# A change to a kernel

A Trainium2 kernel in raw Bass. Each change is traced through the code before it is run; then its result is given, and at the end why.

## The inputs

From the reference program:

~~~python
kernel_name = 'mk_adj_resnorm_d4_adj_r2_1140b7'
~~~

The reference program's inputs, by name, type and shape:

~~~text
x: float32 [64, 128, 128]
adj: float32 [128, 128]
L0_gnn_W: float32 [128, 384]
L1_gnn_W: float32 [3, 128, 128]
L1_gnn_bias: float32 [128]
L2_gnn_W1: float32 [256, 128]
L2_gnn_b1: float32 [256]
L2_gnn_g1: float32 [256]
L2_gnn_be1: float32 [256]
L2_gnn_W2: float32 [128, 256]
L2_gnn_b2: float32 [128]
L2_gnn_g2: float32 [128]
L2_gnn_be2: float32 [128]
L3_gnn_Wg0: float32 [128, 128]
L3_gnn_bg0: float32 [128]
L3_gnn_Wg1: float32 [128, 128]
L3_gnn_bg1: float32 [128]
L3_gnn_Wih: float32 [4, 512, 128]
L3_gnn_Whh: float32 [4, 512, 128]
L3_gnn_bih: float32 [4, 512]
L3_gnn_bhh: float32 [4, 512]
~~~

## The kernel

This version passes the check below. Parts that the changes do not touch are left out, as marked.

~~~python
from contextlib import ExitStack
import concourse.bass as bass
from concourse import mybir
F32 = mybir.dt.float32
F32R = mybir.dt.float32r
ALU = mybir.AluOpType
ACT = mybir.ActivationFunctionType
AX_X = mybir.AxisListType.X
B, N, D = 64, 128, 128
HEADS = 4
HD = D // HEADS
VW = HD + 2
GB = 4
G = B // GB
T = GB * N
TOKENS = B * N
HID = 2
STEPS = 4
GATES = 4
EPS = 1e-5
WORK_A = 16664
WORK_B = 2 * HID * T
WORK_C = 5760
MASKED = -1.0e30
def ds(start, size):
    return bass.ds(start, size)
def need(eng, sem, value):
    if isinstance(value, int) and value <= 0:
        return
    eng.wait_ge(sem, value)
class Turn:
    def __init__(self, m, c, peeled):
        self.m, self.c, self.peeled = m, c, peeled
    def group(self, lag):
        return self.m * 2 + (self.c - lag)
    def half(self, lag):
        return self.m + (self.c - lag) // 2
    def par(self, lag):
        return (self.c - lag) % 2
    def has(self, lag, count=G):
        return not self.peeled or 0 <= self.c - lag < count
def turns(eng, body, first, steady, steady_end, last):
    for c in range(first, steady):
        body(Turn(0, c, True))
    with eng.Fori(0, (steady_end - steady) // 2) as m:
        for u in range(2):
            body(Turn(m, steady + u, False))
    for c in range(steady_end, last):
        body(Turn(0, c, True))
def build(nc, io):
    with ExitStack() as ctx:
        def sb(name, shape, dt=F32, side=None, scope=ctx):
            return scope.enter_context(nc.sbuf_tensor(name, shape, dt, side=side))
        def sem(name):
            return ctx.enter_context(nc.semaphore(name))
        bank = [ctx.enter_context(nc.psum_tensor(f"bank{i}", [128, 512], F32)) for i in range(8)]
# ... lines 57 to 73 left out
        ident = sb("ident", [128, 128])
# ... lines 75 to 95 left out
        def carve(*shape):
            n = 1
            for s in shape:
                n *= s
            a = work[:, spot[0]:spot[0] + n]
            spot[0] += n
            assert spot[0] <= work.shape[1], spot
            if len(shape) == 2:
                a = a.rearrange("p (a b) -> p a b", b=shape[1])
            elif len(shape) == 3:
                a = a.rearrange("p (a b c) -> p a b c", b=shape[1], c=shape[2])
            return a
        xt_in = carve(2, T)
        xg = carve(2, T)
        q_all = carve(T)
        q_head = carve(2, HEADS, T)
        k_t = carve(2, T)
        v_one = carve(2, GB, HEADS * VW)
        scores = carve(2, HEADS * N)
        neg_max = carve(2, HEADS)
        probs = carve(2, HEADS * N)
        probs_t = carve(2, HEADS * N)
        recip = carve(HEADS)
        attn = carve(2, T)
        x1 = carve(2, T)
        agg3 = carve(2, 3 * N)
        s1 = carve(T)
        x2 = carve(T)
        agg_t = carve(T)
        ln_st = carve(2, GB, 6)
        ln_mv = carve(2, GB, 2)
        ln_rs = carve(2, GB)
        def halves(name, shape):
            return [sb(f"{name}_{part}", shape, F32R, side="right", scope=work_a) for part in ("hi", "lo")]
        xt_hi, xt_lo = halves("xt", [D, 2, T])
        x1_hi, x1_lo = halves("x1", [N, 2, T])
        agg_hi, agg_lo = halves("agg", [D, T])
        wqk_hi, wqk_lo = halves("wqk", [D, 2 * D])
        w1t_hi, w1t_lo = halves("w1t", [D, HID * 128])
        adj3_hi, adj3_lo = halves("adj3", [N, 3 * N])
        xt_hi_done, xt_lo_done, x1_hi_done, x1_lo_done, g_lo, qk_split, late_split = map(sem, (
            "xt_hi_done", "xt_lo_done", "x1_hi_done", "x1_lo_done", "g_lo", "qk_split", "late_split"))
        xt_ld = [sem(f"xt_ld{i}") for i in range(2)]
        xg_ld = [sem(f"xg_ld{i}") for i in range(2)]
        qh_ld = [sem(f"qh_ld{i}") for i in range(2)]
        bufs_set = sem("bufs_set")
        adj_loaded, wqkv_loaded, rows_loaded, w_l1_loaded, mlp1_loaded, rest_loaded = map(sem, (
            "adj_loaded", "wqkv_loaded", "rows_loaded", "w_l1_loaded", "mlp1_loaded", "rest_loaded"))
        REST_LOADS = 4
# ... lines 145 to 147 left out
        with nc.Block() as block:
            @block.sync
            def _(sp):
                sp.dma_start(adj[:], io["adj"]).then_inc(adj_loaded, 16)
                sp.dma_start(adjt[:], io["adjt"]).then_inc(adj_loaded, 16)
                sp.dma_start(wqkv[:], io["wqkv"]).then_inc(wqkv_loaded, 16)
                sp.dma_start(xt_in[:, 0, :], io["xt"][:, 0:T]).then_inc(xt_ld[0], 16)
                sp.dma_start(rows[:], io["rows"]).then_inc(rows_loaded, 16)
                sp.dma_start(xt_in[:, 1, :], io["xt"][:, T:2 * T]).then_inc(xt_ld[1], 16)
                for g in range(2):
                    sp.dma_start(xg[:, g, :], io["x"][:, g * T:(g + 1) * T]).then_inc(xg_ld[g], 16)
                sp.dma_start(w_l1[:], io["w_l1"]).then_inc(w_l1_loaded, 16)
                for tile, name in ((w1t, "w1t"), (bn1p, "bn1p")):
                    sp.dma_start(tile[:], io[name]).then_inc(mlp1_loaded, 16)
                for tile, name in ((w2t, "w2t"), (bn2p, "bn2p"), (wg, "wg"), (lstm_b, "lstm_b")):
                    sp.dma_start(tile[:], io[name]).then_inc(rest_loaded, 16)
            @block.gpsimd
            def _(pool):
                pool.memset(ident[:], 0.0).then_inc(pool_setup, 1)
                pool.memset(ones_row[:], 1.0).then_inc(pool_setup, 1)
                pool.memset(neg_half_wide[:], -0.5).then_inc(pool_setup, 1)
                pool.memset(eps_wide[:], EPS).then_inc(pool_setup, 1)
                pool.memset(zero_wide[:], 0.0).then_inc(pool_setup, 1)
                pool.wait_ge(pool_setup, 5)
                pool.affine_select(out=ident[:], in_=ident[:], compare_op=ALU.not_equal, fill=1.0, base=0,
                                   pattern=[[-1, N]], channel_multiplier=1).then_inc(pool_setup, 1)
                pool.memset(q_head[:, 1].rearrange("p h t -> p (h t)"), 0.0).then_inc(bufs_set, 1)
                pool.wait_ge(adj_loaded, 32)
                pool.affine_select(out=adj_split_t[:, 0, :], in_=adjt[:], compare_op=ALU.is_equal, fill=0.0,
                                   base=0, pattern=[[-1, N]], channel_multiplier=1).then_inc(pool_setup, 1)
                pool.affine_select(out=adj_split_t[:, 1, :], in_=adjt[:], compare_op=ALU.is_gt, fill=0.0,
                                   base=0, pattern=[[-1, N]], channel_multiplier=1).then_inc(pool_setup, 1)
                pool.affine_select(out=adj_split_t[:, 2, :], in_=adjt[:], compare_op=ALU.is_gt, fill=0.0,
                                   base=0, pattern=[[1, N]], channel_multiplier=-1).then_inc(pool_setup, 1)
                pool.wait_ge(dve_setup, 8)
                pool.tensor_tensor(degs[:, 5:6], degs[:, 4:5], neg_half[:, 0:1], ALU.pow).then_inc(pool_setup, 1)
            @block.vector
            def _(dve):
                dve.memset(q_head[:, 0].rearrange("p h t -> p (h t)"), 0.0).then_inc(bufs_set, 1)
                dve.memset(v_one.rearrange("p a b v -> p (a b v)"), 1.0).then_inc(bufs_set, 1)
                dve.wait_ge(adj_loaded, 32)
                dve.tensor_scalar(mask[:], adj[:], 0.0, MASKED, ALU.is_equal, ALU.mult).then_inc(dve_setup, 1)
# ... lines 190 to 210 left out
                dve.wait_ge(pe_setup, 2)
                dve.tensor_copy(row_bias[:], bank[1][:, 0:3 * D].rearrange("p (a d) -> p a d", a=3)) \
                   .then_inc(dve_setup, 1)
            @block.tensor
            def _(pe):
                pe.wait_ge(dve_setup, 9)
                pe.wait_ge(pool_setup, 6)
                pe.transpose(bank[0][:, 0:N], anorm[:], ident[:]).then_inc(pe_setup, 1)
                pe.wait_ge(rows_loaded, 16)
                pe.matmul(bank[1][:, 0:3 * D], ones_row[:], rows[:].rearrange("p a d -> p (a d)"),
                          start=True, stop=True).then_inc(pe_setup, 1)
        X, P, A, L, Y, H, S = -2, -1, 0, 1, 2, 3, 4
        q_mm, k_mm, v_mm = sem("q_mm"), sem("k_mm"), sem("v_mm")
        q_out, k_out, v_out = sem("q_out"), sem("k_out"), sem("v_out")
        score_mm, score_max, exp_done = sem("score_mm"), sem("score_max"), sem("exp_done")
        pt_mm, pt_out = sem("pt_mm"), sem("pt_out")
# ... lines 227 to 230 left out
        s1_done, st1, mv1, ve1, rs1, x2_done, x2_kept = (
            sem("s1_done"), sem("st1"), sem("mv1"), sem("ve1"), sem("rs1"), sem("x2_done"), sem("x2_kept"))
        g_hi = sem("g_hi")
        g_mm, g_out, h_mm, h_out, h_stat = sem("g_mm"), sem("g_out"), sem("h_mm"), sem("h_out"), sem("h_stat")
        R0, R1, S0, S1, PTB, OB, YB, ZB = bank
        with nc.Block() as block:
            @block.sync
            def _(sp):
                def load_xt(par, group):
                    sp.dma_start(xt_in[:, par, :], io["xt"][:, ds(group * T, T)]).then_inc(xt_ld[par], 16)
                def load_xg(par, group):
                    sp.dma_start(xg[:, par, :], io["x"][:, ds(group * T, T)]).then_inc(xg_ld[par], 16)
                def turn(t):
                    if t.has(P):
                        sp.wait_ge(bufs_set, 3)
                        need(sp, q_out, t.group(P) + 1)
                        need(sp, score_mm, (t.group(P) - 1) * GB)
                        for h in range(HEADS):
                            sp.dma_start(q_head[HD * h:HD * (h + 1), t.par(P), h, :],
                                         q_all[HD * h:HD * (h + 1), :]).then_inc(qh_ld[t.par(P)], 16)
                        if not t.peeled or t.c - P + 2 < G:
                            need(sp, v_mm, t.group(P) + 1)
                            load_xt(t.par(P), t.group(P) + 2)
                    if t.has(L) and (not t.peeled or t.c - L + 2 < G):
                        need(sp, s0_done, t.group(L) + 1)
                        load_xg(t.par(L), t.group(L) + 2)
                turns(sp, turn, -1, 3, G - 3, G + 1)
            @block.tensor
            def _(pe):
                pe.wait_ge(wqkv_loaded, 16)
                pe.wait_ge(qk_split, 2)
                def split_product(out, weights, data):
                    for k, (w, x) in enumerate(((0, 0), (1, 0), (0, 1))):
                        mm = pe.matmul(out, weights[w], data[x], start=(k == 0), stop=(k == 2))
                    return mm
                def aggregate(t, j):
                    if t.peeled and t.c == Y and j == 0:
                        pe.wait_ge(late_split, 4)
                    if j % 2 == 0:
                        need(pe, x1_lo_done, t.group(Y) * 2 + (j // 2 + 1))
                    need(pe, y_out, t.group(Y) * GB + j)
                    split_product(YB[:, 0:3 * N],
                                  [part[:, t.par(Y), j * D:(j + 1) * D] for part in (x1_hi, x1_lo)],
                                  (adj3_hi[:], adj3_lo[:])).then_inc(y_mm, 1)
                def turn(t):
                    for j in range(GB):
                        s = t.group(A) * GB + j
                        if t.has(A):
                            if j == 0:
                                need(pe, qh_ld[t.par(A)], (t.half(A) + 1) * 16 * HEADS)
                                need(pe, k_out, t.group(A) + 1)
                            need(pe, score_max, s - 1)
                            out = (S0, S1)[j % 2]
                            for h in range(HEADS):
                                mm = pe.matmul(out[:, h * N:(h + 1) * N], q_head[:, t.par(A), h, j * N:(j + 1) * N],
                                               k_t[:, t.par(A), j * N:(j + 1) * N], start=True, stop=True)
                            mm.then_inc(score_mm, 1)
                        if t.has(Y) and j >= 1:
                            aggregate(t, j)
                        lag = A if j >= 1 else L
                        if t.has(lag):
                            need(pe, exp_done, s)
                            need(pe, pt_out, s - 1)
                            for h in range(HEADS):
                                mm = pe.transpose(PTB[:, h * N:(h + 1) * N],
                                                  probs[:, (j + 1) % 2, h * N:(h + 1) * N], ident[:])
                            mm.then_inc(pt_mm, 1)
                        if t.has(Y) and j == 0:
                            aggregate(t, j)
                        if t.has(P):
                            par = t.par(P)
                            if j == 0:
                                need(pe, xt_lo_done, t.group(P) + 1)
                                need(pe, v_out, t.group(P))
                                need(pe, h_out, (t.group(P) - 4) * HID)
                                split_product(R0[:], (wqk_hi[:, 0:D], wqk_lo[:, 0:D]),
                                              (xt_hi[:, par, :], xt_lo[:, par, :])).then_inc(q_mm, 1)
                            if j == 1:
                                need(pe, k_out, t.group(P))
                                need(pe, h_out, (t.group(P) - 4) * HID)
                                split_product(R1[:], (wqk_hi[:, D:2 * D], wqk_lo[:, D:2 * D]),
                                              (xt_hi[:, par, :], xt_lo[:, par, :])).then_inc(k_mm, 1)
                            if j == 2:
                                need(pe, q_out, t.group(P) + 1)
                                for b in range(GB):
                                    mm = pe.matmul(R0[:, b * D:(b + 1) * D], xt_in[:, par, b * N:(b + 1) * N],
                                                   wqkv[:, 2 * D:3 * D], start=True, stop=True)
                                mm.then_inc(v_mm, 1)
                        lag = A if j >= 2 else L
                        if t.has(lag):
# ... lines 321 to 328 left out
                        if t.has(H) and j == 2:
                            need(pe, x2_done, t.group(H) + 1)
                            need(pe, h_out, t.group(H) * HID)
                            if t.has(P):
                                need(pe, k_out, t.group(P) + 1)
                            for b in range(GB):
                                mm = pe.matmul(R1[:, b * N:(b + 1) * N], x2[:, b * D:(b + 1) * D],
                                               ahat_t[:], start=True, stop=True)
                            mm.then_inc(g_mm, 1)
                        if t.has(Y):
                            if t.peeled and t.c == Y and j == 0:
# ... lines 340 to 358 left out
            def _(act):
                def turn(t):
                    for j in range(GB):
                        s = t.group(A) * GB + j
                        if t.has(Y):
                            y = t.group(Y) * GB + j
                            need(act, y_mm, y + 1)
                            need(act, z_mm, y - 1)
                            act.copy(agg3[:, j % 2, :], YB[:, 0:3 * N]).then_inc(y_out, 1)
                        if t.has(X) and j == 0:
                            need(act, xt_ld[t.par(X)], (t.half(X) + 1) * 16)
                            need(act, k_mm, t.group(X) - 1)
                            act.copy(xt_hi[:, t.par(X), :], xt_in[:, t.par(X), :]).then_inc(xt_hi_done, 1)
                        if t.has(P) and j == 0:
                            need(act, q_mm, t.group(P) + 1)
                            need(act, qh_ld[1 - t.par(P)], t.half(P + 1) * 16 * HEADS + 16 * HEADS)
                            act.mul(q_all, R0[:], HD ** -0.5).then_inc(q_out, 1)
                        if t.has(A):
                            need(act, score_max, s + 1)
                            need(act, pt_mm, s - 1)
                            for h in range(HEADS):
                                e = act.activation(probs[:, j % 2, h * N:(h + 1) * N],
                                                   scores[:, j % 2, h * N:(h + 1) * N], ACT.Exp,
                                                   bias=neg_max[:, j % 2, h:h + 1], scale=-1.0)
                            e.then_inc(exp_done, 1)
                        if t.has(H) and j == 2:
                            need(act, g_mm, t.group(H) + 1)
                            need(act, h_mm, t.group(H) * HID)
                            act.copy(agg_hi[:], R1[:]).then_inc(g_hi, 1)
                            act.copy(agg_t, R1[:]).then_inc(g_out, 1)
                        if t.has(L) and j == 3:
                            need(act, x1_done, t.group(L) + 1)
                            need(act, y_mm, (t.group(L) - 1) * GB)
                            for half in range(2):
                                cols = slice(half * (T // 2), (half + 1) * (T // 2))
                                act.copy(x1_hi[:, t.par(L), cols], x1[:, t.par(L), cols]).then_inc(x1_hi_done, 1)
                        if t.has(H) and j == 3:
                            for k, src in enumerate((R0, R1)):
                                need(act, h_mm, t.group(H) * HID + k + 1)
                                act.activation(wide[k][:, ds(t.group(H) * T, T)], src[:], ACT.Identity,
                                               bias=bn1p[:, 0, k:k + 1]).then_inc(h_out, 1)
                turns(act, turn, -2, 4, G - 2, G + 3)
            @block.vector
            def _(dve):
                def carry_waits(word):
                    dve.memset(idle_words[:, word:word + 1], 0.0)
                def ln_stats(i, src, stat_sem, mv_sem, group):
                    for b in range(GB):
                        dve.bn_stats(ln_st[:, i, b, :], src[:, b * D:(b + 1) * D]).then_inc(stat_sem, 1)
                    need(dve, stat_sem, (group + 1) * GB)
                    carry_waits(GB + i)
                    for b in range(GB):
                        dve.bn_aggr(ln_mv[:, i, b, :], ln_st[:, i, b, :]).then_inc(mv_sem, 1)
                def ln_apply(i, src, dst, done):
                    for b in range(GB):
                        op = dve.tensor_scalar(dst[:, b * D:(b + 1) * D], src[:, b * D:(b + 1) * D],
                                               ln_mv[:, i, b, 0:1], ln_rs[:, i, b:b + 1], ALU.subtract, ALU.mult)
                    op.then_inc(done, 1)
                def turn(t):
                    for j in range(GB):
                        s = t.group(A) * GB + j
                        if t.has(H) and j == 0:
                            need(dve, z_mm, (t.group(H) + 1) * GB)
                            need(dve, x1b_done, t.group(H) + 1)
                            dve.tensor_tensor(s1, ZB[:], x1[:, t.par(H), :], ALU.add).then_inc(s1_done, 1)
                        if t.has(A):
                            need(dve, score_mm, s + 1)
                            need(dve, exp_done, s - 1)
                            carry_waits(j)
                            for h in range(HEADS):
                                cols = slice(h * N, (h + 1) * N)
# ... lines 430 to 434 left out
                            need(dve, pt_mm, s)
                            need(dve, av_mm, s - 2)
                            dve.tensor_copy(probs_t[:, (j + 1) % 2, :], PTB[:]).then_inc(pt_out, 1)
                        if t.has(P) and j == 1:
                            need(dve, k_mm, t.group(P) + 1)
                            need(dve, score_mm, (t.group(P) - 1) * GB)
                            dve.tensor_copy(k_t[:, t.par(P), :], R1[:]).then_inc(k_out, 1)
                        if t.has(P) and j == 2:
                            need(dve, v_mm, t.group(P) + 1)
                            need(dve, av_mm, (t.group(P) - 1) * GB)
# ... lines 445 to 458 left out
                        if t.has(H) and j == 0:
                            need(dve, s1_done, t.group(H) + 1)
                            need(dve, ve1, t.group(H))
                            ln_stats(1, s1, st1, mv1, t.group(H))
                        if t.has(S) and j == 0:
                            for k in range(HID):
                                need(dve, h_out, t.group(S) * HID + k + 1)
                                dve.bn_stats(bn_stats1[:, k, ds(t.group(S), 1), :].rearrange("p a s -> p (a s)"),
                                             wide[k][:, ds(t.group(S) * T, T)]).then_inc(h_stat, 1)
                        if t.has(H) and j == 1:
                            need(dve, rs1, t.group(H) + 1)
                            need(dve, g_mm, t.group(H))
                            need(dve, x2_kept, t.group(H))
                            ln_apply(1, s1, x2, x2_done)
                        if t.has(L) and j == 2:
                            need(dve, s0_done, t.group(L) + 1)
                            ln_stats(0, attn[:, t.par(L), :], st0, mv0, t.group(L))
# ... lines 476 to 481 left out
            def _(pool):
                def rstd(i, mv_sem, eps_sem, done, group):
                    need(pool, mv_sem, (group + 1) * GB)
                    pool.tensor_tensor(ln_rs[:, i, :], ln_mv[:, i, :, 1], eps_tile, ALU.add).then_inc(eps_sem, 1)
                    need(pool, eps_sem, group + 1)
                    pool.tensor_tensor(ln_rs[:, i, :], ln_rs[:, i, :], neg_half, ALU.pow).then_inc(done, 1)
                def turn(t):
                    if t.has(X):
                        need(pool, xt_hi_done, t.group(X) + 1)
                        pool.tensor_tensor(xt_lo[:, t.par(X), :], xt_in[:, t.par(X), :],
                                           xt_hi[:, t.par(X), :].bitcast(F32), ALU.subtract).then_inc(xt_lo_done, 1)
                    if t.peeled and t.c == -1:
                        pool.wait_ge(mlp1_loaded, 32)
                        adj3 = adj_split_t[:].rearrange("p a n -> p (a n)")
# ... lines 496 to 499 left out
                            .then_inc(late_split, 1)
                        pool.tensor_tensor(w1t_lo[:], w1t[:], w1t_hi[:].bitcast(F32), ALU.subtract) \
                            .then_inc(late_split, 1)
                    if t.has(H):
                        need(pool, x2_done, t.group(H))
                        rstd(1, mv1, ve1, rs1, t.group(H))
                    if t.has(L):
                        need(pool, av_out, (t.group(L) + 1) * GB)
                        need(pool, xg_ld[t.par(L)], (t.half(L) + 1) * 16)
                        pool.tensor_tensor(attn[:, t.par(L), :], attn[:, t.par(L), :], xg[:, t.par(L), :], ALU.add).then_inc(s0_done, 1)
                    if t.has(H):
                        need(pool, x2_done, t.group(H) + 1)
                        pool.tensor_copy(xres[:, ds(t.group(H) * GB, GB), :].rearrange("p b d -> p (b d)"),
                                         x2).then_inc(x2_kept, 1)
                    if t.has(L):
                        rstd(0, mv0, ve0, rs0, t.group(L))
                    if t.has(H):
                        need(pool, g_out, t.group(H) + 1)
                        pool.tensor_tensor(agg_lo[:], agg_t, agg_hi[:].bitcast(F32), ALU.subtract).then_inc(g_lo, 1)
                    if t.has(L):
                        for half in range(2):
                            cols = slice(half * (T // 2), (half + 1) * (T // 2))
                            need(pool, x1_hi_done, t.group(L) * 2 + (half + 1))
# ... lines 523 to 526 left out
                        pool.tensor_tensor(x1[:, t.par(L), :].rearrange("p (b d) -> p b d", d=D),
                                           x1[:, t.par(L), :].rearrange("p (b d) -> p b d", d=D),
                                           row_bias[:, 0:1, :].broadcast_to([N, GB, D]),
                                           ALU.add).then_inc(x1b_done, 1)
                turns(pool, turn, -2, 4, G - 2, G + 3)
        work_a.close()
        wih_hi, wih_lo, whh_hi, whh_lo = (
            sb(n, [D, STEPS, GATES * D], F32R) for n in ("wih_hi", "wih_lo", "whh_hi", "whh_lo"))
# ... lines 535 to 565 left out
            def _(dve):
                bn_finish_dve(dve, MLP1, [bn_stats1[:, k, :, :].rearrange("p g s -> p (g s)") for k in range(HID)],
                              bn1p[:, 1, :], bn1p[:, 2, :], 0)
                dve.wait_ge(rest_loaded, 16 * REST_LOADS)
                dve.tensor_tensor(gate_bias[:], lstm_b[:, 0, :], lstm_b[:, 1, :], ALU.add).then_inc(bias_sum, 1)
                def turn(t):
                    g = t.group(0)
                    cols = ds(g * T, T)
                    need(dve, mlp_mm, g + 1)
                    dve.tensor_scalar(wide0[:, cols], bank[t.par(0)][:], bn2p[:, 0:1], None, ALU.add) \
                       .then_inc(y2_out, 1)
                    need(dve, y2_out, g + 1)
                    dve.bn_stats(bn_stats2[:, ds(g, 1), :].rearrange("p a s -> p (a s)"), wide0[:, cols]) \
                       .then_inc(y2_stat, 1)
                turns(dve, turn, 0, 2, G, G)
            @block.sync
            def _(sp):
                sp.dma_start(stage[:], io["lstm_w"]).then_inc(stage_loaded, 16)
            @block.gpsimd
            def _(pool):
                bn_finish_pool(pool, MLP1, HID, 0)
                pool.wait_ge(stage_loaded, 16)
                for n, (hi, lo) in enumerate(((wih_hi, wih_lo), (whh_hi, whh_lo))):
                    raw = stage[:, n * STEPS * GATES * D:(n + 1) * STEPS * GATES * D]
                    pool.tensor_copy(hi[:].rearrange("k s g -> k (s g)"), raw).then_inc(w_split, 1)
                    pool.wait_ge(w_split, 2 * n + 1)
                    pool.tensor_tensor(lo[:].rearrange("k s g -> k (s g)"), raw,
                                       hi[:].rearrange("k s g -> k (s g)").bitcast(F32),
                                       ALU.subtract).then_inc(w_split, 1)
            @block.scalar
            def _(act):
                act.wait_ge(bn_dve, BN1_OPS)
                def turn(t):
                    g = t.group(0)
                    need(act, mlp_mm, g - 1)
                    for k in range(HID):
                        act.activation(hid[:, t.par(0), k, :], wide[k][:, ds(g * T, T)], ACT.Relu,
                                       bias=bn_fin[:, k, 5:6], scale=bn_fin[:, k, 4:5]).then_inc(relu_done, 1)
                turns(act, turn, 0, 2, G, G)
            @block.tensor
            def _(pe):
                pe.wait_ge(rest_loaded, 16 * REST_LOADS)
                def turn(t):
                    g = t.group(0)
                    need(pe, y2_out, g - 1)
                    for k in range(HID):
                        need(pe, relu_done, g * HID + k + 1)
                        mm = pe.matmul(bank[t.par(0)][:], w2t[:, k, :], hid[:, t.par(0), k, :],
                                       start=(k == 0), stop=(k == HID - 1))
                    mm.then_inc(mlp_mm, 1)
                turns(pe, turn, 0, 2, G, G)
# ... lines 617 to 644 left out
        def by_batch(a):
            return a.rearrange("p (b d) -> p b d", d=D)
        with nc.Block() as block:
# ... lines 648 to 688 left out
            ON_ACT = 2
# ... lines 690 to 760 left out
            def _(pool):
                bn_finish_pool(pool, MLP2, 1, BN1_OPS)
                def turn(t):
                    if t.has(5):
                        cols = ds(t.group(5) * T, T)
                        need(pool, v1_out, t.group(5) + 1)
                        pool.tensor_tensor(st_lo[:, cols], v1, st_hi[:, cols].bitcast(F32), ALU.subtract) \
                            .then_inc(v1_lo, 1)
                    if t.has(0):
                        g, p = t.group(0), t.par(0)
                        need(pool, mv2, (g + 1) * GB)
                        pool.tensor_tensor(ln2_ve[:, p, :], ln2_mv[:, p, :, 1], eps_tile, ALU.add).then_inc(ve2, 1)
                        need(pool, ve2, g + 1)
                        need(pool, x3_dve, g - 1)
                        need(pool, x3_act, g - 1)
                        pool.tensor_tensor(ln2_rs[:, p, :], ln2_ve[:, p, :], neg_half, ALU.pow).then_inc(rs2, 1)
                        need(pool, rs2, g + 1)
                        pool.tensor_tensor(ln2_sh[:, p, :], ln2_mv[:, p, :, 0], ln2_rs[:, p, :], ALU.mult) \
                            .then_inc(rm2, 1)
                        need(pool, rm2, g + 1)
                        pool.tensor_tensor(ln2_sh[:, p, :], zero_wide[:, 0:GB], ln2_sh[:, p, :], ALU.subtract) \
                            .then_inc(sh2, 1)
                turns(pool, turn, 0, 6, G, G + 5)
            @block.sync
            def _(sp):
                def turn(t):
                    g = t.group(0)
                    need(sp, x3_dve, g + 1)
                    need(sp, x3_act, g + 1)
                    sp.dma_start(xres[:, ds(g * GB, GB), :], by_batch(x3[:, t.par(0), :])) \
                        .then_inc(x3_kept[t.par(0)], 16)
                turns(sp, turn, 0, 2, G, G)
                for par in range(2):
                    sp.wait_ge(x3_kept[par], 16 * (G // 2))
        work_c.close()
        hidden.close()
        C = 512
        I_, F_, G_, O_ = range(GATES)
        def tiles(name, shape, dt=F32):
# ... lines 800 to 861 left out
        EB = 2 * GB
        ET = EB * N
        ETURNS = B // EB
        SLOTS = 4
# ... lines 866 to 954 left out
                    def body(i):
                        for t in range(ps.p):
                            st = Step(ps, i, t)
                            for a in range(2):
                                gates_of(ps, st, a)
                            for a in range(2):
                                tanh_of(ps, st, a)
# ... lines 962 to 1021 left out
            def _(pool):
                for ps in passes:
                    def body(i):
                        for t in range(ps.p):
                            for a in range(2):
                                st = Step(ps, i, t)
                                hi, lo = ((nodes_of(s, ps, i, a, t) for s in (st_hi, st_lo)) if st.last else
                                          (flat(mid_hi[a], ps), flat(mid_lo[a], ps)))
                                need(pool, h_full[a], st.n + 1)
                                pool.tensor_tensor(lo, flat(h_new[a], ps), hi.bitcast(F32), ALU.subtract) \
                                    .then_inc(h_lo[a], 1)
                    rounds_of(pool, ps, body)
                with pool.Fori(0, ETURNS // SLOTS) as m:
                    for u in range(SLOTS):
                        g = m * SLOTS + u
                        mean, var = ln3_mv[u][:, :, 0], ln3_mv[u][:, :, 1]
                        pool.wait_ge(mv3, (g + 1) * EB)
                        pool.tensor_tensor(ln3_ve[u][:], var, eps_wide[:], ALU.add).then_inc(ve3, 1)
                        pool.wait_ge(ve3, g + 1)
                        pool.tensor_tensor(ln3_rs[u][:], ln3_ve[u][:], neg_half_wide[:], ALU.pow).then_inc(rs3, 1)
                        pool.wait_ge(rs3, g + 1)
                        pool.tensor_tensor(ln3_sh[u][:], mean, ln3_rs[u][:], ALU.mult).then_inc(rm3, 1)
                        pool.wait_ge(rm3, g + 1)
                        pool.tensor_tensor(ln3_sh[u][:], zero_wide[:], ln3_sh[u][:], ALU.subtract).then_inc(sh3, 1)
            @block.sync
            def _(sp):
                with sp.Fori(0, ETURNS // SLOTS) as m:
                    for u in range(SLOTS):
                        sp.wait_ge(fin_done, m * SLOTS + (u + 1))
                        sp.dma_start(io["out"][:, ds((m * SLOTS + u) * ET, ET)], fin[u][:]).then_inc(fin_free[u], 16)
                for u in range(SLOTS):
                    sp.wait_ge(fin_free[u], 16 * (1 + ETURNS // SLOTS))
_DRAM = (("x", (N, B * D)), ("xt", (D, TOKENS)), ("adj", (N, N)), ("adjt", (N, N)), ("wqkv", (D, 3 * D)),
# ... lines 1055 to 1057 left out
def kernel(**inputs):
# ... lines 1059 to 1080 left out
    io = {n: nc.dram_tensor(f"in_{n}", s, F32, kind="ExternalInput").ap() for n, s in _DRAM}
    io["out"] = nc.dram_tensor("out", (N, B * D), F32, kind="ExternalOutput").ap()
# ... lines 1083 to 1086 left out
~~~

## The check

Each version is built for the chip and then run in the instruction-level simulator with its race detector on. The run must end, and the outputs must be finite and agree with the reference within bounds. A version can fail by a data race, a semaphore race, a deadlock, NaN or inf, wrong values, a read of memory that it has not written, or a refusal by the build. The simulator fills memory that was never written with NaN and refuses most reads of bytes that still belong to an earlier tile.

## Change 1, to the kernel above

~~~diff
--- before.py
+++ after.py
@@ -18,7 +18,7 @@
 STEPS = 4
 GATES = 4
 EPS = 1e-5
-WORK_A = 16664
+WORK_A = 10020
 WORK_B = 2 * HID * T
 WORK_C = 5760
 MASKED = -1.0e30
@@ -107,19 +107,15 @@
             return a
         xt_in = carve(2, T)
         xg = carve(2, T)
-        q_all = carve(T)
-        q_head = carve(2, HEADS, T)
-        k_t = carve(2, T)
+        qk_full = carve(T)
         v_one = carve(2, GB, HEADS * VW)
         scores = carve(2, HEADS * N)
         neg_max = carve(2, HEADS)
-        probs = carve(2, HEADS * N)
         probs_t = carve(2, HEADS * N)
         recip = carve(HEADS)
         attn = carve(2, T)
         x1 = carve(2, T)
         agg3 = carve(2, 3 * N)
-        s1 = carve(T)
         x2 = carve(T)
         agg_t = carve(T)
         ln_st = carve(2, GB, 6)
@@ -127,7 +123,10 @@
         ln_rs = carve(2, GB)
         def halves(name, shape):
             return [sb(f"{name}_{part}", shape, F32R, side="right", scope=work_a) for part in ("hi", "lo")]
-        xt_hi, xt_lo = halves("xt", [D, 2, T])
+        xt_hi, xt_lo = halves("xt", [D, T])
+        q_hi, q_lo = halves("q", [D, 2, T])
+        k_hi, k_lo = halves("k", [D, T])
+        k_head_hi, k_head_lo = halves("k_head", [D, GB, HEADS, N])
         x1_hi, x1_lo = halves("x1", [N, 2, T])
         agg_hi, agg_lo = halves("agg", [D, T])
         wqk_hi, wqk_lo = halves("wqk", [D, 2 * D])
@@ -135,9 +134,10 @@
         adj3_hi, adj3_lo = halves("adj3", [N, 3 * N])
         xt_hi_done, xt_lo_done, x1_hi_done, x1_lo_done, g_lo, qk_split, late_split = map(sem, (
             "xt_hi_done", "xt_lo_done", "x1_hi_done", "x1_lo_done", "g_lo", "qk_split", "late_split"))
+        q_hi_done, q_lo_done, k_hi_done, k_lo_done = map(sem, ("q_hi_done", "q_lo_done", "k_hi_done", "k_lo_done"))
         xt_ld = [sem(f"xt_ld{i}") for i in range(2)]
         xg_ld = [sem(f"xg_ld{i}") for i in range(2)]
-        qh_ld = [sem(f"qh_ld{i}") for i in range(2)]
+        kh_ld = [sem(f"kh_ld{i}") for i in range(2)]
         bufs_set = sem("bufs_set")
         adj_loaded, wqkv_loaded, rows_loaded, w_l1_loaded, mlp1_loaded, rest_loaded = map(sem, (
             "adj_loaded", "wqkv_loaded", "rows_loaded", "w_l1_loaded", "mlp1_loaded", "rest_loaded"))
@@ -171,7 +171,7 @@
                 pool.wait_ge(pool_setup, 5)
                 pool.affine_select(out=ident[:], in_=ident[:], compare_op=ALU.not_equal, fill=1.0, base=0,
                                    pattern=[[-1, N]], channel_multiplier=1).then_inc(pool_setup, 1)
-                pool.memset(q_head[:, 1].rearrange("p h t -> p (h t)"), 0.0).then_inc(bufs_set, 1)
+                pool.memset(k_head_lo[:].rearrange("p b h n -> p (b h n)").bitcast(F32), 0.0).then_inc(bufs_set, 1)
                 pool.wait_ge(adj_loaded, 32)
                 pool.affine_select(out=adj_split_t[:, 0, :], in_=adjt[:], compare_op=ALU.is_equal, fill=0.0,
                                    base=0, pattern=[[-1, N]], channel_multiplier=1).then_inc(pool_setup, 1)
@@ -179,11 +179,14 @@
                                    base=0, pattern=[[-1, N]], channel_multiplier=1).then_inc(pool_setup, 1)
                 pool.affine_select(out=adj_split_t[:, 2, :], in_=adjt[:], compare_op=ALU.is_gt, fill=0.0,
                                    base=0, pattern=[[1, N]], channel_multiplier=-1).then_inc(pool_setup, 1)
+                pool.wait_ge(xt_hi_done, 1)
+                pool.tensor_tensor(xt_lo[:], xt_in[:, 0, :], xt_hi[:].bitcast(F32), ALU.subtract) \
+                    .then_inc(xt_lo_done, 1)
                 pool.wait_ge(dve_setup, 8)
                 pool.tensor_tensor(degs[:, 5:6], degs[:, 4:5], neg_half[:, 0:1], ALU.pow).then_inc(pool_setup, 1)
             @block.vector
             def _(dve):
-                dve.memset(q_head[:, 0].rearrange("p h t -> p (h t)"), 0.0).then_inc(bufs_set, 1)
+                dve.memset(k_head_hi[:].rearrange("p b h n -> p (b h n)").bitcast(F32), 0.0).then_inc(bufs_set, 1)
                 dve.memset(v_one.rearrange("p a b v -> p (a b v)"), 1.0).then_inc(bufs_set, 1)
                 dve.wait_ge(adj_loaded, 32)
                 dve.tensor_scalar(mask[:], adj[:], 0.0, MASKED, ALU.is_equal, ALU.mult).then_inc(dve_setup, 1)
@@ -211,6 +214,10 @@
                 dve.wait_ge(pe_setup, 2)
                 dve.tensor_copy(row_bias[:], bank[1][:, 0:3 * D].rearrange("p (a d) -> p a d", a=3)) \
                    .then_inc(dve_setup, 1)
+            @block.scalar
+            def _(act):
+                act.wait_ge(xt_ld[0], 16)
+                act.copy(xt_hi[:], xt_in[:, 0, :]).then_inc(xt_hi_done, 1)
             @block.tensor
             def _(pe):
                 pe.wait_ge(dve_setup, 9)
@@ -233,6 +240,7 @@
         g_hi = sem("g_hi")
         g_mm, g_out, h_mm, h_out, h_stat = sem("g_mm"), sem("g_out"), sem("h_mm"), sem("h_out"), sem("h_stat")
         R0, R1, S0, S1, PTB, OB, YB, ZB = bank
+        KH_LOADS = 16 * 2 * HEADS
         with nc.Block() as block:
             @block.sync
             def _(sp):
@@ -240,20 +248,28 @@
                     sp.dma_start(xt_in[:, par, :], io["xt"][:, ds(group * T, T)]).then_inc(xt_ld[par], 16)
                 def load_xg(par, group):
                     sp.dma_start(xg[:, par, :], io["x"][:, ds(group * T, T)]).then_inc(xg_ld[par], 16)
+                def scatter(t, half):
+                    need(sp, score_mm, (t.group(P) - 1) * GB + (half + 1) * (GB // 2))
+                    batches = slice(half * (GB // 2), (half + 1) * (GB // 2))
+                    for flat_k, blocks in ((k_hi, k_head_hi), (k_lo, k_head_lo)):
+                        for h in range(HEADS):
+                            rows_h = slice(HD * h, HD * (h + 1))
+                            k_rows = flat_k[rows_h, :].rearrange("p (b n) -> p b n", n=N)[:, batches, :]
+                            sp.dma_start(blocks[rows_h, batches, h, :].bitcast(F32), k_rows.bitcast(F32)) \
+                              .then_inc(kh_ld[half], 16)
                 def turn(t):
                     if t.has(P):
                         sp.wait_ge(bufs_set, 3)
-                        need(sp, q_out, t.group(P) + 1)
-                        need(sp, score_mm, (t.group(P) - 1) * GB)
-                        for h in range(HEADS):
-                            sp.dma_start(q_head[HD * h:HD * (h + 1), t.par(P), h, :],
-                                         q_all[HD * h:HD * (h + 1), :]).then_inc(qh_ld[t.par(P)], 16)
+                        need(sp, k_lo_done, t.group(P) + 1)
+                        scatter(t, 0)
                         if not t.peeled or t.c - P + 2 < G:
                             need(sp, v_mm, t.group(P) + 1)
                             load_xt(t.par(P), t.group(P) + 2)
                     if t.has(L) and (not t.peeled or t.c - L + 2 < G):
                         need(sp, s0_done, t.group(L) + 1)
                         load_xg(t.par(L), t.group(L) + 2)
+                    if t.has(P):
+                        scatter(t, 1)
                 turns(sp, turn, -1, 3, G - 3, G + 1)
             @block.tensor
             def _(pe):
@@ -277,14 +293,15 @@
                         s = t.group(A) * GB + j
                         if t.has(A):
                             if j == 0:
-                                need(pe, qh_ld[t.par(A)], (t.half(A) + 1) * 16 * HEADS)
-                                need(pe, k_out, t.group(A) + 1)
+                                need(pe, q_lo_done, t.group(A) + 1)
+                            if j % 2 == 0:
+                                need(pe, kh_ld[j // 2], (t.group(A) + 1) * KH_LOADS)
                             need(pe, score_max, s - 1)
-                            out = (S0, S1)[j % 2]
-                            for h in range(HEADS):
-                                mm = pe.matmul(out[:, h * N:(h + 1) * N], q_head[:, t.par(A), h, j * N:(j + 1) * N],
-                                               k_t[:, t.par(A), j * N:(j + 1) * N], start=True, stop=True)
-                            mm.then_inc(score_mm, 1)
+                            rows_q = slice(j * N, (j + 1) * N)
+                            split_product((S0, S1)[j % 2][:],
+                                          (q_hi[:, t.par(A), rows_q], q_lo[:, t.par(A), rows_q]),
+                                          [part[:, j].rearrange("p h n -> p (h n)")
+                                           for part in (k_head_hi, k_head_lo)]).then_inc(score_mm, 1)
                         if t.has(Y) and j >= 1:
                             aggregate(t, j)
                         lag = A if j >= 1 else L
@@ -293,7 +310,7 @@
                             need(pe, pt_out, s - 1)
                             for h in range(HEADS):
                                 mm = pe.transpose(PTB[:, h * N:(h + 1) * N],
-                                                  probs[:, (j + 1) % 2, h * N:(h + 1) * N], ident[:])
+                                                  scores[:, (j + 1) % 2, h * N:(h + 1) * N], ident[:])
                             mm.then_inc(pt_mm, 1)
                         if t.has(Y) and j == 0:
                             aggregate(t, j)
@@ -304,14 +321,14 @@
                                 need(pe, v_out, t.group(P))
                                 need(pe, h_out, (t.group(P) - 4) * HID)
                                 split_product(R0[:], (wqk_hi[:, 0:D], wqk_lo[:, 0:D]),
-                                              (xt_hi[:, par, :], xt_lo[:, par, :])).then_inc(q_mm, 1)
+                                              (xt_hi[:], xt_lo[:])).then_inc(q_mm, 1)
                             if j == 1:
-                                need(pe, k_out, t.group(P))
+                                need(pe, k_hi_done, t.group(P))
                                 need(pe, h_out, (t.group(P) - 4) * HID)
                                 split_product(R1[:], (wqk_hi[:, D:2 * D], wqk_lo[:, D:2 * D]),
-                                              (xt_hi[:, par, :], xt_lo[:, par, :])).then_inc(k_mm, 1)
+                                              (xt_hi[:], xt_lo[:])).then_inc(k_mm, 1)
                             if j == 2:
-                                need(pe, q_out, t.group(P) + 1)
+                                need(pe, q_hi_done, t.group(P) + 1)
                                 for b in range(GB):
                                     mm = pe.matmul(R0[:, b * D:(b + 1) * D], xt_in[:, par, b * N:(b + 1) * N],
                                                    wqkv[:, 2 * D:3 * D], start=True, stop=True)
@@ -330,7 +347,7 @@
                             need(pe, x2_done, t.group(H) + 1)
                             need(pe, h_out, t.group(H) * HID)
                             if t.has(P):
-                                need(pe, k_out, t.group(P) + 1)
+                                need(pe, k_hi_done, t.group(P) + 1)
                             for b in range(GB):
                                 mm = pe.matmul(R1[:, b * N:(b + 1) * N], x2[:, b * D:(b + 1) * D],
                                                ahat_t[:], start=True, stop=True)
@@ -365,22 +382,30 @@
                             need(act, y_mm, y + 1)
                             need(act, z_mm, y - 1)
                             act.copy(agg3[:, j % 2, :], YB[:, 0:3 * N]).then_inc(y_out, 1)
-                        if t.has(X) and j == 0:
-                            need(act, xt_ld[t.par(X)], (t.half(X) + 1) * 16)
-                            need(act, k_mm, t.group(X) - 1)
-                            act.copy(xt_hi[:, t.par(X), :], xt_in[:, t.par(X), :]).then_inc(xt_hi_done, 1)
                         if t.has(P) and j == 0:
                             need(act, q_mm, t.group(P) + 1)
-                            need(act, qh_ld[1 - t.par(P)], t.half(P + 1) * 16 * HEADS + 16 * HEADS)
-                            act.mul(q_all, R0[:], HD ** -0.5).then_inc(q_out, 1)
+                            need(act, k_lo_done, t.group(P))
+                            act.mul(qk_full, R0[:], HD ** -0.5).then_inc(q_out, 1)
+                            need(act, score_mm, (t.group(P) - 1) * GB)
+                            act.mul(q_hi[:, t.par(P), :], R0[:], HD ** -0.5).then_inc(q_hi_done, 1)
                         if t.has(A):
                             need(act, score_max, s + 1)
-                            need(act, pt_mm, s - 1)
                             for h in range(HEADS):
-                                e = act.activation(probs[:, j % 2, h * N:(h + 1) * N],
+                                e = act.activation(scores[:, j % 2, h * N:(h + 1) * N],
                                                    scores[:, j % 2, h * N:(h + 1) * N], ACT.Exp,
                                                    bias=neg_max[:, j % 2, h:h + 1], scale=-1.0)
                             e.then_inc(exp_done, 1)
+                        if t.has(P) and j == 1:
+                            need(act, k_mm, t.group(P) + 1)
+                            need(act, q_lo_done, t.group(P) + 1)
+                            act.copy(qk_full, R1[:]).then_inc(k_out, 1)
+                            for half in range(2):
+                                need(act, kh_ld[half], t.group(P) * KH_LOADS)
+                            act.copy(k_hi[:], R1[:]).then_inc(k_hi_done, 1)
+                        if t.has(X) and j == 2:
+                            need(act, xt_ld[t.par(X)], (t.half(X) + 1) * 16)
+                            need(act, k_mm, t.group(X))
+                            act.copy(xt_hi[:], xt_in[:, t.par(X), :]).then_inc(xt_hi_done, 1)
                         if t.has(H) and j == 2:
                             need(act, g_mm, t.group(H) + 1)
                             need(act, h_mm, t.group(H) * HID)
@@ -397,7 +422,7 @@
                                 need(act, h_mm, t.group(H) * HID + k + 1)
                                 act.activation(wide[k][:, ds(t.group(H) * T, T)], src[:], ACT.Identity,
                                                bias=bn1p[:, 0, k:k + 1]).then_inc(h_out, 1)
-                turns(act, turn, -2, 4, G - 2, G + 3)
+                turns(act, turn, -1, 5, G - 3, G + 3)
             @block.vector
             def _(dve):
                 def carry_waits(word):
@@ -420,10 +445,10 @@
                         if t.has(H) and j == 0:
                             need(dve, z_mm, (t.group(H) + 1) * GB)
                             need(dve, x1b_done, t.group(H) + 1)
-                            dve.tensor_tensor(s1, ZB[:], x1[:, t.par(H), :], ALU.add).then_inc(s1_done, 1)
+                            dve.tensor_tensor(x1[:, t.par(H), :], ZB[:], x1[:, t.par(H), :], ALU.add).then_inc(s1_done, 1)
                         if t.has(A):
                             need(dve, score_mm, s + 1)
-                            need(dve, exp_done, s - 1)
+                            need(dve, pt_mm, s - 1)
                             carry_waits(j)
                             for h in range(HEADS):
                                 cols = slice(h * N, (h + 1) * N)
@@ -435,10 +460,6 @@
                             need(dve, pt_mm, s)
                             need(dve, av_mm, s - 2)
                             dve.tensor_copy(probs_t[:, (j + 1) % 2, :], PTB[:]).then_inc(pt_out, 1)
-                        if t.has(P) and j == 1:
-                            need(dve, k_mm, t.group(P) + 1)
-                            need(dve, score_mm, (t.group(P) - 1) * GB)
-                            dve.tensor_copy(k_t[:, t.par(P), :], R1[:]).then_inc(k_out, 1)
                         if t.has(P) and j == 2:
                             need(dve, v_mm, t.group(P) + 1)
                             need(dve, av_mm, (t.group(P) - 1) * GB)
@@ -459,7 +480,7 @@
                         if t.has(H) and j == 0:
                             need(dve, s1_done, t.group(H) + 1)
                             need(dve, ve1, t.group(H))
-                            ln_stats(1, s1, st1, mv1, t.group(H))
+                            ln_stats(1, x1[:, t.par(H), :], st1, mv1, t.group(H))
                         if t.has(S) and j == 0:
                             for k in range(HID):
                                 need(dve, h_out, t.group(S) * HID + k + 1)
@@ -469,7 +490,7 @@
                             need(dve, rs1, t.group(H) + 1)
                             need(dve, g_mm, t.group(H))
                             need(dve, x2_kept, t.group(H))
-                            ln_apply(1, s1, x2, x2_done)
+                            ln_apply(1, x1[:, t.par(H), :], x2, x2_done)
                         if t.has(L) and j == 2:
                             need(dve, s0_done, t.group(L) + 1)
                             ln_stats(0, attn[:, t.par(L), :], st0, mv0, t.group(L))
@@ -486,10 +507,6 @@
                     need(pool, eps_sem, group + 1)
                     pool.tensor_tensor(ln_rs[:, i, :], ln_rs[:, i, :], neg_half, ALU.pow).then_inc(done, 1)
                 def turn(t):
-                    if t.has(X):
-                        need(pool, xt_hi_done, t.group(X) + 1)
-                        pool.tensor_tensor(xt_lo[:, t.par(X), :], xt_in[:, t.par(X), :],
-                                           xt_hi[:, t.par(X), :].bitcast(F32), ALU.subtract).then_inc(xt_lo_done, 1)
                     if t.peeled and t.c == -1:
                         pool.wait_ge(mlp1_loaded, 32)
                         adj3 = adj_split_t[:].rearrange("p a n -> p (a n)")
@@ -500,6 +517,10 @@
                             .then_inc(late_split, 1)
                         pool.tensor_tensor(w1t_lo[:], w1t[:], w1t_hi[:].bitcast(F32), ALU.subtract) \
                             .then_inc(late_split, 1)
+                    if t.has(P):
+                        need(pool, q_hi_done, t.group(P) + 1)
+                        pool.tensor_tensor(q_lo[:, t.par(P), :], qk_full, q_hi[:, t.par(P), :].bitcast(F32),
+                                           ALU.subtract).then_inc(q_lo_done, 1)
                     if t.has(H):
                         need(pool, x2_done, t.group(H))
                         rstd(1, mv1, ve1, rs1, t.group(H))
@@ -507,6 +528,9 @@
                         need(pool, av_out, (t.group(L) + 1) * GB)
                         need(pool, xg_ld[t.par(L)], (t.half(L) + 1) * 16)
                         pool.tensor_tensor(attn[:, t.par(L), :], attn[:, t.par(L), :], xg[:, t.par(L), :], ALU.add).then_inc(s0_done, 1)
+                    if t.has(P):
+                        need(pool, k_hi_done, t.group(P) + 1)
+                        pool.tensor_tensor(k_lo[:], qk_full, k_hi[:].bitcast(F32), ALU.subtract).then_inc(k_lo_done, 1)
                     if t.has(H):
                         need(pool, x2_done, t.group(H) + 1)
                         pool.tensor_copy(xres[:, ds(t.group(H) * GB, GB), :].rearrange("p b d -> p (b d)"),
@@ -516,6 +540,10 @@
                     if t.has(H):
                         need(pool, g_out, t.group(H) + 1)
                         pool.tensor_tensor(agg_lo[:], agg_t, agg_hi[:].bitcast(F32), ALU.subtract).then_inc(g_lo, 1)
+                    if t.has(X):
+                        need(pool, xt_hi_done, t.group(X) + 1)
+                        pool.tensor_tensor(xt_lo[:], xt_in[:, t.par(X), :], xt_hi[:].bitcast(F32), ALU.subtract) \
+                            .then_inc(xt_lo_done, 1)
                     if t.has(L):
                         for half in range(2):
                             cols = slice(half * (T // 2), (half + 1) * (T // 2))
@@ -528,7 +556,7 @@
                                            x1[:, t.par(L), :].rearrange("p (b d) -> p b d", d=D),
                                            row_bias[:, 0:1, :].broadcast_to([N, GB, D]),
                                            ALU.add).then_inc(x1b_done, 1)
-                turns(pool, turn, -2, 4, G - 2, G + 3)
+                turns(pool, turn, -1, 5, G - 3, G + 3)
         work_a.close()
         wih_hi, wih_lo, whh_hi, whh_lo = (
             sb(n, [D, STEPS, GATES * D], F32R) for n in ("wih_hi", "wih_lo", "whh_hi", "whh_lo"))
~~~

### Trace

1. Hunks, with T=512, GB=4, G=16, HD=32.
- `WORK_A` 16664 → 10020.
- `q_all`, `q_head`, `k_t`, `probs`, `s1` dropped; `qk_full` added.
- `xt_hi/lo` single-buffered; new F32R tiles `q_hi/lo`, `k_hi/lo`, `k_head_hi/lo`.
- Semaphores `q_hi_done`, `q_lo_done`, `k_hi_done`, `k_lo_done`; `kh_ld` replaces `qh_ld`.
- Setup: `k_head` memsets through `.bitcast(F32)`; ACT and Pool split `xt` group 0.
- `KH_LOADS` = 128; SP `scatter` in two halves.
- PE: scores by `split_product` into S0/S1; transposes read `scores`; R0/R1 reuse waits on `q_hi_done`, `k_hi_done`.
- ACT: writes `qk_full`, `q_hi`, `k_hi`; Exp in place; `xt_hi` copy at j=2; turns (-1, 5, 13, 19).
- DVE: `x1` in place of `s1`; waits on `pt_mm`; `k_t` copy removed.
- Pool: `q_lo`, `k_lo`, moved `xt_lo`; same new turns.

2. Space. The carves are 1024+1024+512+1088+1024+8+1024+4+1024+1024+768+512+512+48+16+8 = 9620 words, within 10020. The constant falls by 6644 words; the F32R tiles grow by -1024+2048+1024+4096 = 6144. The allocation of `work` is left out, so no total can be formed; by these numbers the sum falls by 500 words.

3. Turn ranges. The steady part covers c=5..12, four trips of two. `group(X)` = c+2 gives 1 at c=-1, 7 at c=5, 14 at c=12, 15 at peeled c=13; group 0 comes from setup. `half(X)` at c=5, m=0 is 3, and group 7 is the fourth load on `xt_ld[1]`: 64 matches. All lags lie in 0..15 in the steady turns (S gives 1..8, X gives 7..14).

4. Single `xt_hi/lo`. Can group g overwrite g-1 under its readers? `need(act, k_mm, t.group(X))` asks 1 for g=1, 8 for g=8, 15 for g=15: the K product of g-1. The Trainium skill, PSUM page, states that matmuls complete in program order, so the Q product is covered. Pool's read of `xt_hi` for g-1 precedes both through `xt_lo_done`. Pool's `xt_lo` write waits `xt_hi_done` g+1, downstream of the same `k_mm`.

5. `qk_full`. The Q write waits `k_lo_done` ≥ g, the K write `q_lo_done` ≥ g+1; each is the increment of the Pool instruction that read the previous content. Pool reads `qk_full` after `q_hi_done` or `k_hi_done`, carried by the later ACT instruction, not by the writer. The skill calls the ScalarE queue strict FIFO and does not spell out completion order. Both instructions are 512-column reads of one bank, the writer first; a small doubt stays open here.

6. `q_hi/lo[par]`. `need(act, score_mm, (t.group(P) - 1) * GB)`: g=2 asks 4 (scores of group 0), g=15 asks 56 (through group 13). That frees the parity slot. Pool's `q_lo` write follows by `q_hi_done`, and PE reads after `q_lo_done` g+1.

7. `k_hi`, `k_lo`, scatter. Each half issues 2×4 DMAs of 16, so 128 per group, equal to `KH_LOADS`. ACT overwrites `k_hi` after both `kh_ld` reach g·128, the full scatter of g-1; `k_lo` follows by `k_hi_done`. Scatter reads after `k_lo_done` g+1. Destination: half 0 of g=1 waits `score_mm` 2 (batches 0,1 of group 0), half 1 waits 4; g=8 waits 30 and 32; g=15 waits 58 and 60. For g=0 the values are -2 and 0 and are skipped; `bufs_set` 3 orders the memsets. Can later DMAs fill a count early? Group g+1's DMAs need `k_lo_done` g+2, behind ACT's wait, and `score_mm` behind PE's wait, so only the intended eight meet each wait.

8. Values. `out[q, (h,k)]` = Σ_d `q[d,q]`·`k_head[d,j,h,k]`; only rows 32h..32h+31 of block h are non-zero, the rest hold the memset zeros. The layout equals the old one, 512 columns fill one bank, `start` is set on the first of three matmuls, and the scale sits on both `qk_full` and `q_hi`.

9. In-place `scores`. DVE's write for step s waits `pt_mm` ≥ s-1, the transposes of s-2, last readers of that slot; these waited on `exp_done`, which covers `neg_max`. The removed ACT wait on `pt_mm` is inherited through `score_max`. s=0,1 skip; s=63 asks 62.

10. In-place `x1[par(H)]`. The add waits `x1b_done`; statistics and `ln_apply` follow `s1_done`. Group h+2 reuses the slot in the same turn; that write is left out. Pool's `rstd(0, ...)` stands after `need(pool, x2_done, t.group(H) + 1)`, so `rs0` of that turn carries the end of the last read.

11. Removed waits and cycles. DVE's `k_mm` wait reappears on ACT, `k_out` and `q_out` are replaced by the later increments, so R0 and R1 are rewritten only after both ACT reads. In turn c: PE `q_mm` (j=0) → ACT `q_hi` → Pool `q_lo` → ACT `k_hi` (j=1) → PE `g_mm` (j=2) and Pool `k_lo` → SP half 0 → PE turn c+1. ACT's `kh_ld[1]` wait needs scores of turn c-1 only. `xt_hi` at j=2 needs `k_mm` of j=1. Every edge points forward; no cycle appears in the printed lines.

12. Operand legality. Pool touches SBUF only; the DMAs are SBUF to SBUF, [32, 2, 128] on both sides, partitions in dim 0. Who writes `k_head_hi/lo`, and as what type? The tiles are F32R and `split_product` feeds them to the matmul as F32R. Their only writers are `memset(... .bitcast(F32), 0.0)` and `dma_start(blocks[...].bitcast(F32), ...)`, both with F32 outputs. The Trainium skill, DMA page, says a float32r destination always counts as a cast and needs the GpSimd queue; the bitcast sidesteps that on SP, and so no float32r-typed write ever produces these bytes. Every other printed F32R operand (`xt_hi`, `agg_lo`, `w1t_lo`, `wih_hi`, and the new `q_hi`, `k_lo`) is written under its F32R type and bitcast only when read. Numerically the copied bytes are already rounded. Whether the build accepts a float32r matmul operand with float32 writers, the Trainium skill does not say.

13. Weighing. Counts, ordering, first writes and values close in steps 2 to 11, with a small doubt in step 5 and an unprinted write in step 10; the riskiest access, the scatter over `k_head`, is closed by the `score_mm` wait in `scatter`. The type mismatch of step 12 is plain in the printed lines, holds on every schedule, and would be met at build time before any simulation. A refusal there is the slightly likelier forecast; if the build accepts it, the run is expected to pass.

Verdict before the run: the build refuses it (chance of passing: 42 in 100).

### Result

The version passed the check.

## Why change 1 passed

A near version was refused by the build:

~~~text
ValueError: only gpsimd can initiate dmas that cast (dtypes that differ, or float32r to float32r), but attempted to cast in_=AP(tensor=SBTensorHandle(name='k_hi', shape=VecI64([128, 512]), dtype=dt.float32r, base_partition=0, manual_sbuf_range=None, manual_base_name=None, donated_from=None), offset=0, ap=[[512, 32], [128, 2], [1, 128]], const_val=None, runtime_checks=(), dep_tracking_offset=None) to out=AP(tensor=SBTensorHandle(name='k_head_hi', shape=VecI64([128, 4, 4, 128]), dtype=dt.float32r, base_partition=0, manual_sbuf_range=None, manual_base_name=None, donated_from=None), offset=0, ap=[[2048, 32], [512, 2], [1, 128]], const_val=None, runtime_checks=(), dep_tracking_offset=None)
[cut]
~~~

From that version to this one:

~~~diff
--- before.py
+++ after.py
@@ -255,6 +255,6 @@
                         for h in range(HEADS):
                             rows_h = slice(HD * h, HD * (h + 1))
-                            sp.dma_start(blocks[rows_h, batches, h, :],
-                                         flat_k[rows_h, :].rearrange("p (b n) -> p b n", n=N)[:, batches, :]) \
+                            k_rows = flat_k[rows_h, :].rearrange("p (b n) -> p b n", n=N)[:, batches, :]
+                            sp.dma_start(blocks[rows_h, batches, h, :].bitcast(F32), k_rows.bitcast(F32)) \
                               .then_inc(kh_ld[half], 16)
                 def turn(t):
~~~

The weakest place is the scatter, where SP copies `k_hi`, `k_lo` into `k_head_hi`, `k_head_lo`, all F32R tiles. The near version issued that copy on plain views and was refused: "only gpsimd can initiate dmas that cast (dtypes that differ, or float32r to float32r)", naming `k_hi` and `k_head_hi`. The Trainium skill, "DMA: Bandwidth & Descriptors", states the same rule: a float32r destination always casts, and a casting DMA needs the GpSimd queue. The line `sp.dma_start(blocks[rows_h, batches, h, :].bitcast(F32), k_rows.bitcast(F32))` makes both sides float32, so nothing casts. The check fired on the operand types of that one DMA; with the views changed, the build accepted the matmul reading those tiles as F32R.

Values hold because `k_hi` and `k_lo` are written under F32R by ACT and Pool, the DMA copies those bytes unchanged, and the other blocks keep the memset zeros.

Ordering holds through `need(sp, score_mm, (t.group(P) - 1) * GB + (half + 1) * (GB // 2))`, which keeps the scatter behind the scores of the previous group (2 and 4 for group 1), and through `KH_LOADS` = 8 DMAs × 16 = 128, awaited by PE before reading and by ACT before rewriting `k_hi`. A run on the chip: not run.

The trace in hindsight. Step 12 found the deciding line and the rule, then raised a further doubt: "no float32r-typed write ever produces these bytes". It admitted that "the Trainium skill does not say" whether that is refused, yet step 13 called a refusal "the slightly likelier forecast". That the build would refuse these float32 writers, memsets and SBUF to SBUF DMAs, was assumed without any source. The cited rule concerns the types of one DMA's operands, and the printed `.bitcast(F32)` on both sides satisfies it; step 12 had itself noted the bytes were already rounded. With steps 2 to 11 closed, the printed lines pointed to a pass.

Step 7 has no slip: `need` skips -2 and 0 for the two halves of group 0, and the waits 30 and 32 for group 8 and 58 and 60 for group 15 recount correctly. The doubt of step 5 raised no race in the run.

To carry over. When an SBUF to SBUF DMA issued from SP or ACT fills a float32r tile, check that both its operands are viewed as float32, since a float32r destination counts as a cast and needs GpSimd; here the build then accepted the matmul reading that tile as float32r.
